# A change to a kernel

A Trainium2 kernel in raw Bass. Each change is traced through the code before it is run; then its result is given, and at the end why.

## The inputs

The reference program's inputs, by name, type and shape:

~~~text
x: float32 [4, 256, 64, 64]
L0_conv_qkv_w: float32 [768, 256, 1, 1]
L0_conv_qkv_g: float32 [768]
L0_conv_qkv_b: float32 [768]
L0_conv_qkv_m: float32 [768]
L0_conv_qkv_v: float32 [768]
L0_conv_proj_w: float32 [256, 256, 1, 1]
L0_conv_proj_g: float32 [256]
L0_conv_proj_b: float32 [256]
L0_conv_proj_m: float32 [256]
L0_conv_proj_v: float32 [256]
L0_conv_pe_w: float32 [256, 1, 7, 7]
L0_conv_pe_g: float32 [256]
L0_conv_pe_b: float32 [256]
L0_conv_pe_m: float32 [256]
L0_conv_pe_v: float32 [256]
L1_conv_w_off: float32 [27, 256, 3, 3]
L1_conv_b_off: float32 [27]
L1_conv_w_dcn: float32 [256, 256, 3, 3]
L1_conv_b_dcn: float32 [256]
~~~

## The kernel

This version passes the check below. Parts that the changes do not touch are left out, as marked.

~~~python
import numpy as np
import concourse.bass as bass
from concourse import mybir
from contextlib import ExitStack
F32 = mybir.dt.float32
F16 = mybir.dt.float16
I32 = mybir.dt.int32
ALU = mybir.AluOpType
ACT = mybir.ActivationFunctionType
AX = mybir.AxisListType
B, C, H, W = 4, 256, 64, 64
P = 128
KC = C // P
AREA = 4
NA = B * AREA
AN = H * W // AREA
HEADS, HD = 8, C // 8
HG, HQ = 2, 4
NT = AN // P
CH = AN // 512
# ... lines 21 to 23 left out
MS = 32.0
PAIRS = H // 2
TAPS = 9
GH, GW = H + 3, W + 4
REC = 2 * C
TE = 5
TCH = 8
# ... lines 31 to 33 left out
QB, KB, PEB, PJB = 0, 2, 4, 6
class Chain:
    def __init__(self, eng, sem, base=0):
        self.eng, self.sem, self.base, self.n = eng, sem, base, 0
    def did(self, ins):
        ins.then_inc(self.sem, 1)
        self.n += 1
        return self.n
    def wait(self, n=None):
        self.eng.wait_ge(self.sem, self.base + (self.n if n is None else n))
# ... lines 44 to 46 left out
def build(nc, xa, consts, bn, vbn, wq, wv, wp, toe, woff, boff, basep, wd, bd, out):
    top = ExitStack()
    with top:
        def sb(ctx, name, shape, dt=F32):
            return ctx.enter_context(nc.sbuf_tensor(name, shape, dt))
        def pb(ctx, name, shape, dt=F32):
            return ctx.enter_context(nc.psum_tensor(name, shape, dt))
        def sem(name):
            return top.enter_context(nc.semaphore(name))
# ... lines 56 to 59 left out
        tab = nc.dram_tensor("gather_table", (B * GH * GW, REC), F32).ap()
        cst = sb(top, "cst", [P, 3, P])
        ident, gavg, flip = cst[:, 0, :], cst[:, 1, :], cst[:, 2, :]
# ... lines 63 to 72 left out
        def groupnorm_table(dve, ch, s_mom, s_avg, s_var, s_std, psum):
# ... lines 74 to 79 left out
            dve.tensor_tensor(rst[:, :, :], grp[:, :, :, 1], tmp[:, :, :], ALU.subtract).then_inc(s_var, 1)
# ... lines 81 to 84 left out
            for b in range(B):
                for k in range(KC):
                    dst = gn[:, b * AREA:(b + 1) * AREA, :]
# ... lines 88 to 92 left out
        with ExitStack() as st:
# ... lines 94 to 103 left out
            with nc.Block() as block:
# ... lines 105 to 114 left out
                def _(dve):
# ... lines 116 to 121 left out
                    dve.tensor_scalar(bns[:, 3, :], bns[:, 3, :], BN_EPS, None, ALU.add).then_inc(s_bv, 1)
# ... lines 123 to 130 left out
                    first = ch.n
                    STEPS = AREA * KC * CH + KC
                    with dve.Fori(0, B) as b:
                        lp = Chain(dve, s_ch, b * STEPS + first)
                        for a in range(AREA):
                            dve.wait_ge(s_x[a % 2], b * 32 + (a // 2 + 1) * 16)
                            for k in range(KC):
                                for c in range(CH):
                                    lp.did(dve.bn_stats(bst[:, a, k, c, :], xs[:, a % 2, k, c * 512:(c + 1) * 512]))
                            lp.wait()
                            dve.sem_inc(s_used, 1)
                        for k in range(KC):
                            lp.did(dve.bn_aggr(grp[:, 0, k, :], bst[:, :, k, :, :]))
# ... lines 144 to 148 left out
                    ch2 = Chain(dve, s_ch, first + B * STEPS)
# ... lines 150 to 157 left out
                def _(pe):
                    pe.wait_ge(s_cst, 32)
                    pe.wait_ge(s_mom, 1)
                    pe.matmul(pst[:, :], gavg, mom[:, :, :, :].rearrange("p b k s -> p (b k s)"),
                              start=True, stop=True).then_inc(s_avg, 1)
        with ExitStack() as st:
            wqk = sb(st, "wqk", [P, KC, 4, P])
            wvs = sb(st, "wvs", [P, KC, C])
            vrow = sb(st, "vrow", [P, 4, C])
            vsc = sb(st, "vsc", [P, C])
            vsh = sb(st, "vsh", [P, C])
            ones = sb(st, "ones", [P, HD])
# ... lines 170 to 180 stand in the diff
            mrow = sb(st, "mrow", [HQ * NT, HG, P])
            mhi = sb(st, "mhi", [HQ * NT, HG, P], F16)
            mlo = sb(st, "mlo", [HQ * NT, HG, P], F16)
# ... lines 184 to 195 stand in the diff
            s_qk, s_qke = sem("s_qk"), sem("s_qk_evac")
            s_v = sem("s_v")
# ... lines 198 to 244 stand in the diff
                    sp.dma_start(wqk[:, :, :, :], wq).then_inc(s_w, 16)
                    sp.dma_start(wvs[:, :, :], wv).then_inc(s_w, 16)
                    sp.dma_start(vrow[:, :, :], vbn.unsqueeze(0).broadcast_to([P, 4, C])).then_inc(s_w, 16)
# ... lines 248 to 291 stand in the diff
                    sp.wait_ge(s_out, 16 * NA)
                    sp.wait_ge(s_vout, 16 * NA)
                @block.gpsimd
                def _(gp):
                    gp.memset(ones[:, :], 1.0).then_inc(s_ready, 1)
                    def normalise(j):
                        src = gn[:, j:j + 1, :] if isinstance(j, int) else gn[:, bass.ds(j, 1), :]
                        gp.tensor_copy(cur[:, :], src.rearrange("p a s -> p (a s)")).then_inc(s_cur, 1)
                        gp.wait_ge(s_cur, j + 1)
                        gp.wait_ge(s_xin, j * 16 + 16)
                        gp.sem_inc(s_gate, 1)
                        for k in range(KC):
                            gp.tensor_scalar(xn[:, k, :], xin[:, k, :], cur[:, 2 * k:2 * k + 1],
# ... lines 305 to 315 stand in the diff
                            gp.wait_ge(s_den, i * HG + g)
                        else:
                            gp.wait_ge(s_pa, i * (HG * ADDS * HP) + (g * ADDS * HP + (m - 2) * HP + h + 1))
# ... lines 319 to 325 stand in the diff
                                    gp.wait_ge(s_v, i * NT + NT)
# ... lines 327 to 357 stand in the diff
                        act.wait_ge(s_pv, i * (HG * NT) + ((g + 1) * NT + 1))
# ... lines 359 to 375 stand in the diff
                                for h in range(HQ):
                                    slot = m * HQ + h
                                    if not (first and g == 0 and m < 2):
                                        added(i, g, m, h)
                                    for c in range(CH):
                                        n = slot * CH + c
# ... lines 382 to 402 stand in the diff
                    ch.step(dve.reciprocal(vsh[:, :], vsc[:, :]))
                    ch.step(dve.tensor_tensor(vsc[:, :], vrow[:, 0, :], vsh[:, :], ALU.mult))
                    ch.step(dve.tensor_tensor(vrow[:, 2, :], vrow[:, 2, :], vsc[:, :], ALU.mult))
                    ch.did(dve.tensor_tensor(vsh[:, :], vrow[:, 1, :], vrow[:, 2, :], ALU.subtract))
                    for k in range(KC):
                        ch.did(dve.tensor_tensor(wvs[:, k, :], wvs[:, k, :], vsc[:, :], ALU.mult))
# ... lines 409 to 426 stand in the diff
                        dve.tensor_tensor(mlo[:, g, :], mrow[:, g, :], mhi[:, g, :], ALU.subtract).then_inc(s_ms, 1)
                    def add(i, g, m):
                        h = HQ - 1
                        dve.wait_ge(s_e, i * (HG * EXN) + (E0 + g * EXN + (m * HQ + h + 1) * CH))
                        if m == 1:
                            dve.wait_ge(s_den, i * HG + g)
                        else:
# ... lines 434 to 577 stand in the diff
        with ExitStack() as st:
            tb = [sb(st, f"toep{n}", [P, TCH, TE, P]) for n in range(2)]
            vc = sb(st, "vc", [P, 2, TCH, B, PAIRS])
            s_vc = sem("s_vc")
            pc = [pb(st, f"pc{n}", [P, 4, B, PAIRS]) for n in range(4)]
            s_va, s_t = sem("s_va"), [sem("s_t0"), sem("s_t1")]
            s_tp, s_te = sem("s_toep_mm"), sem("s_toep_evac")
            QUADS = 2 * TCH // 4
            with nc.Block() as block:
                @block.sync
                def _(sp):
                    for b in range(B):
                        sp.dma_start(va[:, b, :, :].rearrange("p (a t) c -> p a t c", a=AREA),
                                     v_d[b * AREA:(b + 1) * AREA].rearrange("a p t c -> p a t c")).then_inc(s_va, 16)
                    with sp.Fori(0, C // (2 * TCH)) as i:
                        for n in range(2):
                            sp.wait_ge(s_tp, i * QUADS + (n + 1) * QUADS // 2)
                            for r in range(2):
                                row = i * (2 * TCH * TE) + (r * C + n * TCH) * TE
                                src = bass.AP(toe.tensor, row * (2 * P), [[2, W], [2 * P, TCH * TE], [1, P]])
                                sp.dma_start(tb[n][W * r:W * r + W, :, :, :].rearrange("p c e w -> p (c e) w"),
                                             src).then_inc(s_t[n], 16)
                @block.tensor
                def _(pe):
                    pe.wait_ge(s_va, 16 * B)
                    pe.sem_inc(s_tp, QUADS)
                    with pe.Fori(0, C // (2 * TCH)) as i:
                        for q in range(QUADS):
# ... lines 606 to 609 left out
                            for c4 in range(4):
                                c = q * 4 + c4
                                for n, j in enumerate((0, -1, 1, -2, 2)):
                                    lo, hi = max(0, -j), PAIRS - max(0, j)
                                    mm = pe.matmul(
# ... lines 615 to 618 left out
                            mm.then_inc(s_tp, 1)
# ... lines 620 to 629 left out
                def evac(eng, copy, odd):
                    with eng.Fori(0, C // (2 * TCH)) as i:
                        for q in range(odd, QUADS, 2):
                            eng.wait_ge(s_tp, i * QUADS + QUADS + q + 1)
                            eng.wait_ge(s_te, i * QUADS + q + 4)
# ... lines 635 to 643 left out
        with ExitStack() as st:
# ... lines 645 to 662 left out
            with nc.Block() as block:
                @block.sync
                def _(sp):
# ... lines 666 to 675 left out
                    sp.wait_ge(s_x1o, 16 * NA)
# ... lines 677 to 685 left out
                def _(pe):
                    pe.wait_ge(s_w, 16)
                    with pe.Fori(0, NA) as i:
                        pe.wait_ge(s_pin, i + 1)
                        for k in range(KC):
                            for c in range(CH):
                                n = k * CH + c
                                pe.wait_ge(s_pes, i * NTL)
                                for t in range(4):
                                    mm = pe.transpose(ptr[n][:, t * P:(t + 1) * P],
                                                      pin[:, c * 4 + t, k * P:(k + 1) * P], flip)
                                mm.then_inc(s_tr, 1)
                        pe.wait_ge(s_y, i * NTL + NTL)
                        for o in range(KC):
                            for c in range(CH):
                                pe.wait_ge(s_pje, i * NTL)
                                for k in range(KC):
                                    mm = pe.matmul(ppj[o * CH + c][:, :], wpj[:, k, o, :],
                                                   y[:, k, c * 512:(c + 1) * 512], start=k == 0, stop=k == KC - 1)
                                mm.then_inc(s_pj, 1)
# ... lines 706 to 728 left out
                def _(dve):
                    with dve.Fori(0, NA) as i:
                        dve.wait_ge(s_in, i * 32 + 32)
                        dve.wait_ge(s_pj, i * NTL)
                        for n in range(NTL):
# ... lines 734 to 736 left out
                            dve.tensor_tensor(y[:, k, sl], pes[:, k, sl], ya[:, k, sl], ALU.add).then_inc(s_y, 1)
                        dve.wait_ge(s_x1o, i * 16)
                        for n in range(NTL):
# ... lines 740 to 742 left out
                            dve.tensor_tensor(x1[:, k, sl], pj[:, k, sl], xr[:, k, sl], ALU.add).then_inc(s_x1, 1)
# ... lines 744 to 752 left out
                    dve.wait_ge(s_ch, NA)
# ... lines 754 to 763 left out
        with ExitStack() as st:
# ... lines 765 to 796 left out
            with nc.Block() as block:
                @block.sync
                def _(sp):
# ... lines 800 to 804 left out
                    for b in range(B):
                        for yy in (0, GH - 1):
                            sp.dma_start(t4[b, yy, :, :], zero[0:GW, :]).then_inc(s_zd, 16)
                        sp.dma_start(t4[b, 1, 2:2 + W, 0:C], zero[0:W, 0:C]).then_inc(s_zd, 16)
                        sp.dma_start(t4[b, GH - 2, 2:2 + W, C:REC], zero[0:W, 0:C]).then_inc(s_zd, 16)
                        for x in (0, 1, GW - 2, GW - 1):
                            sp.dma_start(t4[b, 1:GH - 1, x, :], zero[0:GH - 2, :]).then_inc(s_zd, 16)
                    with sp.Fori(0, B) as b:
                        for a in range(AREA):
# ... lines 814 to 818 left out
                            for r in range(2):
                                for up in range(2):
                                    first = ((16 * a + r + 1 + up) * GW + 2) * REC + (0 if up else C)
                                    dst = bass.AP(tab.tensor, b * (GH * GW * REC) + first,
                                                  [[REC, W], [2 * GW * REC, NT], [1, C]])
                                    sp.dma_start(dst, pix[W * r:W * r + W, :, :]).then_inc(s_tab, 16)
                    sp.wait_ge(s_tab, 16 * 4 * NA)
                    sp.wait_ge(s_zd, 16 * 8 * B)
                @block.gpsimd
                def _(gp):
# ... lines 829 to 833 left out
                    with gp.Fori(0, B) as b:
# ... lines 835 to 838 left out
                        for a in range(AREA):
# ... lines 840 to 842 left out
                            for k in range(KC):
                                gp.tensor_scalar(xq[:, k, :], xin[:, k, :], cur[:, 2 * k:2 * k + 1],
                                                 cur[:, 2 * k + 1:2 * k + 2], ALU.mult, ALU.add).then_inc(s_xq, 1)
# ... lines 846 to 1121 left out
    ch = np.arange(C)
# ... lines 1123 to 1145 left out
    ident = np.eye(P, dtype=np.float32)
# ... lines 1147 to 1173 left out
~~~

## The check

Each version is built for the chip and then run in the instruction-level simulator with its race detector on. The run must end, and the outputs must be finite and agree with the reference within bounds. A version can fail by a data race, a semaphore race, a deadlock, NaN or inf, wrong values, a read of memory that it has not written, or a refusal by the build. The simulator fills memory that was never written with NaN and refuses most reads of bytes that still belong to an earlier tile. The race detector takes semaphore waits and drains, with what follows from them, as order. Queue order serves between TensorE's matmuls and transposes, except in the row-tile case below; on another engine it does not order a compute instruction's write after an earlier compute instruction's read, whatever the distance. It also counts as data races, when nothing orders them, two engines on one PSUM bank and 32-partition quadrant, reads included; two matmuls from different row tiles of one tiling mode into one bank and quadrant; and two Pool instructions in which different Q7 cores both read or both write the same 16 partitions, the cores being counted from each operand's start partition. A wait on an engine's compute instruction covers its earlier compute instructions. Most reads of SBUF or PSUM bytes last written under another tensor's name are refused, padding included.

## Change 1, to the kernel above

~~~diff
--- before.py
+++ after.py
@@ -170,11 +170,11 @@
             xin = sb(st, "xin", [P, KC, AN])
             cur = sb(st, "cur", [P, 4])
             xn = sb(st, "xn", [P, KC, AN])
-            qkf = sb(st, "qkf", [P, 4, AN])
-            qkh = sb(st, "qkh", [P, 4, AN], F16)
-            qkl = sb(st, "qkl", [P, 4, AN], F16)
-            qs = sb(st, "qs", [98, HG, HQ, AN], F16)
-            ks = sb(st, "ks", [98, HG, HQ, AN], F16)
+            qkf = sb(st, "qkf", [P, 2, AN])
+            qkh = sb(st, "qkh", [P, 2, AN], F16)
+            qkl = sb(st, "qkl", [P, 2, AN], F16)
+            qs2 = sb(st, "qs", [98, 2, HG, HQ, AN], F16)
+            ks2 = sb(st, "ks", [98, 2, HG, HQ, AN], F16)
             vt = sb(st, "vt", [P, NT, C])
             nmx = sb(st, "nmx", [P, HG, HQ * NT, CH])
             nm = sb(st, "nm", [P, HG, HQ * NT])
@@ -184,12 +184,13 @@
             pr = sb(st, "pr", [P, 2, HQ, AN])
             psum = sb(st, "psum", [P, HG, HQ, AN])
             num = sb(st, "num", [P, CH, 512])
-            dnm = sb(st, "dnm", [P, CH, 512])
+            rcp = sb(st, "rcp", [P, NT * HQ])
+            rbc = sb(st, "rbc", [P, NT * HQ, HD])
             yo = sb(st, "yo", [P, HG, CH, 512])
             ering = [pb(st, f"ering{n}", [P, 512]) for n in range(2)]
             mring = [pb(st, f"mring{n}", [P, 512]) for n in range(2)]
+            wring = [pb(st, f"wring{n}", [P, 512]) for n in range(2)]
             acc = pb(st, "acc", [P, CH, 512])
-            den = pb(st, "den", [P, CH, 512])
             s_w = sem("s_w")
             s_ready = sem("s_setup_done")
             s_xin, s_cur, s_xn = sem("s_xin"), sem("s_cur"), sem("s_xn")
@@ -198,47 +199,46 @@
             s_hl = sem("s_hilo")
             s_stk = [sem("s_stacked0"), sem("s_stacked1")]
             s_mm = sem("s_max_scores")
-            s_mf = sem("s_mring_read_by_dve")
+            s_mf = sem("s_max_taken")
+            s_ve, s_tt = sem("s_v_evac"), sem("s_max_transpose_read")
             s_nm, s_mt, s_ms = sem("s_nm"), sem("s_max_transposed"), sem("s_max_split")
             s_mrow = [sem("s_maxrow0"), sem("s_maxrow1")]
             s_s, s_e, s_pv = sem("s_scores"), sem("s_exp"), sem("s_pv")
-            s_fin, s_rl, s_yo = sem("s_acc_copied"), sem("s_recip"), sem("s_yo")
+            s_fin, s_yo = sem("s_acc_copied"), sem("s_yo")
             s_out, s_vout = sem("s_att_out"), sem("s_v_out")
             s_pn, s_dv = sem("s_pool_norm"), sem("s_dve_chain2")
             s_pa, s_da = sem("s_added_by_pool"), sem("s_added_by_dve")
-            s_den, s_dn = sem("s_den"), sem("s_den_copied")
+            s_den, s_rc = sem("s_den"), sem("s_recip")
+            s_rb, s_rt = sem("s_recip_broadcast"), sem("s_recip_transposed")
             s_vs = sem("s_vstd")
-            QKN = 4 * CH
+            QKN = 2 * CH
             MXN = HQ * NT * CH
             EXN = NT * HQ * CH
-            DSLOT = 3
-            QSLOTS = 5
-            FIRST_MAX = (7, 8)
+            V_AT = (1, 5)
+            DSLOT = 6
+            RSLOT = DSLOT + 3
+            QK_AT = ((RSLOT + 2, RSLOT + 6), (0, 4))
+            M_END = NT * HQ - 4
             SLOTS = NT * HQ
             HP = HQ - 1
             ADDS = NT - 1
             STK = 16 * 6 * HQ
             E0 = 1024
-            U_V, U_M1 = 0, NT
-            U_T1 = U_M1 + MXN
-            U_QK = U_T1 + 1
-            U_M0 = U_QK + QKN
-            U_T0 = U_M0 + MXN
-            USES = U_T0 + 1
-            READS = USES - QKN
-            AHEAD = MXN + 1
-            def reads(i, use):
-                return i * READS + (AHEAD + (use if use < U_QK else use - QKN) + 1)
+            def mcount(j, g, n):
+                return j * (HG * MXN) + (g * MXN + n)
+            def qcount(j, g, n):
+                return j * (2 * QKN) + (g * QKN + 2 * n)
             def share(slot, first, last, n):
                 if not first <= slot < last:
                     return range(0)
                 k = last - first
                 return range(n * (slot - first) // k, n * (slot - first + 1) // k)
             def over_areas(eng, body):
-                body(0, True, False)
-                with eng.Fori(1, NA - 1) as i:
-                    body(i, False, False)
-                body(NA - 1, False, True)
+                body(0, 0, True, False)
+                with eng.Fori(1, NA - 2, 2) as i:
+                    body(i, 1, False, False)
+                    body(i + 1, 0, False, False)
+                body(NA - 1, 1, False, True)
             with nc.Block() as block:
                 @block.sync
                 def _(sp):
@@ -248,44 +248,42 @@
                     def load_x(j):
                         src = xa[j:j + 1] if isinstance(j, int) else xa[bass.ds(j, 1)]
                         sp.dma_start(xin[:, :, :], src.rearrange("a p k n -> p (a k) n")).then_inc(s_xin, 16)
-                    def stack(j, g):
+                    def stack(j, odd, g):
                         sp.wait_ge(s_hl, j * 4 + (2 * g + 2))
                         for h in range(HQ):
                             rows = slice(HD * h, HD * h + HD)
-                            q, k = 2 * g, 2 * g + 1
-                            for dst, r, src, t in ((qs, 0, qkh, q), (qs, 1, qkl, q), (qs, 2, qkh, q),
-                                                   (ks, 0, qkh, k), (ks, 1, qkh, k), (ks, 2, qkl, k)):
-                                sp.dma_start(dst[HD * r:HD * r + HD, g, h, :], src[rows, t, :]
+                            for dst, r, src, t in ((qs2, 0, qkh, 0), (qs2, 1, qkl, 0), (qs2, 2, qkh, 0),
+                                                   (ks2, 0, qkh, 1), (ks2, 1, qkh, 1), (ks2, 2, qkl, 1)):
+                                sp.dma_start(dst[HD * r:HD * r + HD, odd, g, h, :], src[rows, t, :]
                                              ).then_inc(s_stk[g], 16)
-                    def max_rows(j, g):
+                    def max_rows(j, odd, g):
                         sp.wait_ge(s_ms, j * (2 * HG) + (2 * g + 2))
                         for r, src in ((96, mhi), (97, mlo)):
-                            sp.dma_start(qs[r:r + 1, g, :, :].rearrange("o h n -> o (h n)"),
+                            sp.dma_start(qs2[r:r + 1, odd, g, :, :].rearrange("o h n -> o (h n)"),
                                          src[:, g, :]).then_inc(s_mrow[g], 16)
                     def store(dst, j, src, done):
                         to = dst[j:j + 1] if isinstance(j, int) else dst[bass.ds(j, 1)]
                         sp.dma_start(to.rearrange("a p t c -> p (a t) c"), src).then_inc(done, 16)
                     yo_all = yo[:, :, :, :].rearrange("p g c n -> p g (c n)")
-                    def body(i, first, last):
-                        if not first:
-                            sp.wait_ge(s_pv, i * (HG * NT) + 1)
-                        stack(i, 1)
+                    def body(i, odd, first, last):
                         if not last:
                             sp.wait_ge(s_xn, i + 1)
                             load_x(i + 1)
-                        sp.wait_ge(s_mf, reads(i, U_V + NT - 1))
+                        sp.wait_ge(s_ve, i * NT + NT)
                         store(v_d, i, vt[:, :, :], s_vout)
                         if not first:
                             sp.wait_ge(s_yo, i * (HG * CH))
                             store(ya_d, i - 1, yo_all, s_out)
-                        max_rows(i, 1)
                         if not last:
-                            sp.wait_ge(s_pv, i * (HG * NT) + (NT + 1))
-                            stack(i + 1, 0)
-                            max_rows(i + 1, 0)
+                            stack(i + 1, 1 - odd, 0)
+                        max_rows(i, odd, 1)
+                        if not last:
+                            stack(i + 1, 1 - odd, 1)
+                            max_rows(i + 1, 1 - odd, 0)
                     load_x(0)
-                    stack(0, 0)
-                    max_rows(0, 0)
+                    stack(0, 0, 0)
+                    stack(0, 0, 1)
+                    max_rows(0, 0, 0)
                     over_areas(sp, body)
                     sp.wait_ge(s_yo, NA * HG * CH)
                     store(ya_d, NA - 1, yo_all, s_out)
@@ -305,11 +303,15 @@
                                              cur[:, 2 * k + 1:2 * k + 2], ALU.mult, ALU.add).then_inc(s_pn, 1)
                         gp.wait_ge(s_pn, j * KC + KC)
                         gp.sem_inc(s_xn, 1)
-                    def split(j, t):
-                        gp.wait_ge(s_qke, j * (2 * QKN) + (t + 1) * 2 * CH)
-                        gp.wait_ge(s_stk[t // 2], j * STK)
+                    def split(j, g):
+                        gp.wait_ge(s_qke, qcount(j, g, QKN))
+                        if g:
+                            gp.wait_ge(s_stk[0], j * STK + STK)
+                        elif not isinstance(j, int) or j:
+                            gp.wait_ge(s_stk[1], j * STK)
                         gp.sem_inc(s_gate, 1)
-                        gp.tensor_tensor(qkl[:, t, :], qkf[:, t, :], qkh[:, t, :], ALU.subtract).then_inc(s_hl, 1)
+                        for t in range(2):
+                            gp.tensor_tensor(qkl[:, t, :], qkf[:, t, :], qkh[:, t, :], ALU.subtract).then_inc(s_hl, 1)
                     def add(i, g, m, h):
                         gp.wait_ge(s_e, i * (HG * EXN) + (E0 + g * EXN + (m * HQ + h + 1) * CH))
                         if m == 1:
@@ -319,7 +321,7 @@
                         gp.sem_inc(s_gate, 1)
                         gp.tensor_tensor(psum[:, g, h, :], pr[:, 0, h, :] if m == 1 else psum[:, g, h, :],
                                          pr[:, m % 2, h, :], ALU.add).then_inc(s_pa, 1)
-                    def body(i, first, last):
+                    def body(i, odd, first, last):
                         for g in range(HG):
                             if not last:
                                 if g == 0:
@@ -327,31 +329,30 @@
                                     gp.sem_inc(s_gate, 1)
                                     normalise(i + 1)
                                 else:
-                                    split(i + 1, 0)
                                     split(i + 1, 1)
                             for m in range(1, NT):
                                 for h in range(HP):
                                     add(i, g, m, h)
-                                if m in (2, 3) and g and not last:
-                                    split(i + 1, m)
+                                if m == 3 and g == 0 and not last:
+                                    split(i + 1, 0)
                     normalise(0)
-                    for t in range(4):
-                        split(0, t)
+                    split(0, 0)
+                    split(0, 1)
                     over_areas(gp, body)
                 @block.scalar
                 def _(act):
                     act.sem_inc(s_e, E0)
                     act.wait_ge(s_vs, 1)
                     act.activation(vsc[:, :], vrow[:, 3, :], ACT.Sqrt).then_inc(s_vs, 1)
-                    def qk_evac(j, n):
+                    def qk_evac(j, g, n):
                         t, c = n // CH, n % CH
-                        act.wait_ge(s_qk, j * QKN + (n + 1))
-                        if c == 0:
-                            act.wait_ge(s_hl, j * 4)
-                            act.wait_ge(s_stk[t // 2], j * STK)
-                        col = (QB, KB, QB + 1, KB + 1)[t]
+                        act.wait_ge(s_qk, j * (2 * QKN) + (g * QKN + n + 1))
+                        if n == 0 and (g or not isinstance(j, int) or j):
+                            act.wait_ge(s_hl, j * 4 + 2 * g)
+                            act.wait_ge(s_stk[1 - g], j * STK + g * STK)
+                        col = (QB, KB)[t] + g
                         for dst in (qkf, qkh):
-                            act.activation(dst[:, t, c * 512:(c + 1) * 512], mring[(U_QK + n) % 2][:, :],
+                            act.activation(dst[:, t, c * 512:(c + 1) * 512], wring[(n + 1 - g) % 2][:, :],
                                            ACT.Identity, bias=bsh[:, col:col + 1], scale=bsc[:, col:col + 1]
                                            ).then_inc(s_qke, 1)
                     def copy_num(i, g):
@@ -359,17 +360,18 @@
                         act.wait_ge(s_yo, i * (HG * CH) + g * CH)
                         for c in range(CH):
                             act.copy(num[:, c, :], acc[:, c, :]).then_inc(s_fin, 1)
-                    def copy_den(i, g):
-                        act.wait_ge(s_den, i * HG + (g + 2))
-                        for c in range(CH):
-                            act.copy(dnm[:, c, :], den[:, c, :]).then_inc(s_dn, 1)
+                    def spread(i, g):
+                        act.wait_ge(s_rc, i * HG + (g + 1))
+                        act.wait_ge(s_rt, i * (HG * CH) + g * CH)
+                        act.copy(rbc[:, :, :], rcp[:, :].unsqueeze(2).broadcast_to([P, NT * HQ, HD])
+                                 ).then_inc(s_rb, 1)
                     def added(i, g, m, h):
                         done = m - 2 if m > 3 else (-1, 0, 1, 1)[m]
                         if h < HP:
                             act.wait_ge(s_pa, i * (HG * ADDS * HP) + (g * ADDS * HP + (done - 1) * HP + h + 1))
                         else:
                             act.wait_ge(s_da, i * (HG * ADDS) + (g * ADDS + done))
-                    def body(i, first, last):
+                    def body(i, odd, first, last):
                         for g in range(HG):
                             for m in range(NT):
                                 act.wait_ge(s_pv, i * (HG * NT) + (g * NT + m))
@@ -382,21 +384,22 @@
                                         act.wait_ge(s_s, i * (HG * EXN) + (g * EXN + n + 1))
                                         act.activation(pr[:, m % 2, h, c * 512:(c + 1) * 512], ering[n % 2][:, :],
                                                        ACT.Exp).then_inc(s_e, 1)
-                                    if slot in (1, DSLOT + 1) and not (first and g == 0):
+                                    if slot in (HQ, RSLOT - 1) and not (first and g == 0):
                                         before = (i, 0) if g else (i - 1, 1)
-                                        (copy_num if slot == 1 else copy_den)(*before)
-                                    if g == 1 and not last:
-                                        for n in share(slot, 0, QSLOTS, QKN):
-                                            qk_evac(i + 1, n)
-                    for n in range(QKN):
-                        qk_evac(0, n)
+                                        (copy_num if slot == HQ else spread)(*before)
+                                    if not last:
+                                        for n in share(slot, *QK_AT[g], QKN):
+                                            qk_evac(i + 1, g, n)
+                    for g in range(HG):
+                        for n in range(QKN):
+                            qk_evac(0, g, n)
                     over_areas(act, body)
                     copy_num(NA - 1, 1)
-                    copy_den(NA - 1, 1)
+                    spread(NA - 1, 1)
                 @block.vector
                 def _(dve):
                     ch = Chain(dve, s_dv)
-                    ch.did(dve.memset(ks[96:98, :, :, :], MS))
+                    ch.did(dve.memset(ks2[96:98, :, :, :, :], MS))
                     dve.wait_ge(s_w, 48)
                     dve.tensor_scalar(vrow[:, 3, :], vrow[:, 3, :], BN_EPS, None, ALU.add).then_inc(s_vs, 1)
                     dve.wait_ge(s_vs, 2)
@@ -409,18 +412,17 @@
                     ch.wait()
                     dve.sem_inc(s_ready, 1)
                     def max_chunk(j, g, n):
-                        u = U_M1 if g else U_M0
-                        dve.wait_ge(s_mm, j * (HG * MXN) + (g * MXN + n + 1))
-                        dve.tensor_reduce(nmx[:, g, n // CH, n % CH:n % CH + 1], mring[(u + n) % 2][:, :],
+                        dve.wait_ge(s_mm, mcount(j, g, n + 1))
+                        dve.tensor_reduce(nmx[:, g, n // CH, n % CH:n % CH + 1], mring[n % 2][:, :],
                                           AX.X, ALU.max, negate=True).then_inc(s_mf, 1)
-                    def max_end(j, g):
-                        u, i = (U_M1, j) if g else (U_M0, j - 1)
-                        dve.wait_ge(s_mf, reads(i, u + MXN - 1))
+                    def max_all(j, g):
+                        dve.wait_ge(s_mf, mcount(j, g, MXN))
                         dve.tensor_reduce(nm[:, g, :], nmx[:, g, :, :], AX.X, ALU.min).then_inc(s_nm, 1)
+                    def max_parts(j, g):
                         dve.wait_ge(s_mt, j * HG + (g + 1))
-                        dve.tensor_scalar(mrow[:, g, :], mring[(u + MXN) % 2][0:HQ * NT, 0:P], 1.0 / MS, None,
-                                          ALU.mult).then_inc(s_mf, 1)
-                        dve.wait_ge(s_mf, reads(i, u + MXN))
+                        dve.tensor_scalar(mrow[:, g, :], wring[1][0:HQ * NT, 0:P], 1.0 / MS, None,
+                                          ALU.mult).then_inc(s_tt, 1)
+                        dve.wait_ge(s_tt, j * HG + (g + 1))
                         dve.wait_ge(s_mrow[g], j * 32)
                         dve.tensor_copy(mhi[:, g, :], mrow[:, g, :]).then_inc(s_ms, 1)
                         dve.wait_ge(s_ms, j * (2 * HG) + (2 * g + 1))
@@ -434,144 +436,196 @@
                             dve.wait_ge(s_da, i * (HG * ADDS) + (g * ADDS + m - 1))
                         dve.tensor_tensor(psum[:, g, h, :], pr[:, 0, h, :] if m == 1 else psum[:, g, h, :],
                                           pr[:, m % 2, h, :], ALU.add).then_inc(s_da, 1)
+                    def recip(i, g):
+                        dve.wait_ge(s_den, i * HG + (g + 2))
+                        dve.wait_ge(s_rb, i * HG + g)
+                        dve.reciprocal(rcp[:, :], wring[0][:, 0:NT * HQ]).then_inc(s_rc, 1)
                     def divide(i, g):
-                        dve.wait_ge(s_dn, i * (HG * CH) + (g + 1) * CH)
                         dve.wait_ge(s_fin, i * (HG * CH) + (g + 1) * CH)
                         if g == 0:
                             dve.wait_ge(s_out, i * 16)
                         for c in range(CH):
-                            dve.reciprocal(dnm[:, c, :], dnm[:, c, :]).then_inc(s_rl, 1)
-                        for c in range(CH):
-                            dve.wait_ge(s_rl, i * (HG * CH) + (g * CH + c + 1))
-                            dve.tensor_tensor(yo[:, g, c, :], num[:, c, :], dnm[:, c, :], ALU.mult).then_inc(s_yo, 1)
-                    def body(i, first, last):
-                        dve.wait_ge(s_vout, i * 16)
-                        if not first:
-                            dve.wait_ge(s_pv, i * (HG * NT) + 1)
-                        for t in range(NT):
-                            dve.wait_ge(s_v, i * NT + (t + 1))
-                            dve.tensor_tensor(vt[:, t, :], mring[(U_V + t) % 2][:, 0:C], vsh[:, :], ALU.add
-                                              ).then_inc(s_mf, 1)
+                            dve.wait_ge(s_rt, i * (HG * CH) + (g * CH + c + 1))
+                            dve.tensor_tensor(yo[:, g, c, :], num[:, c, :], wring[1 - c][:, :], ALU.mult
+                                              ).then_inc(s_yo, 1)
+                    def body(i, odd, first, last):
                         for g in range(HG):
-                            if not (first and g == 0):
-                                divide(*((i, 0) if g else (i - 1, 1)))
+                            before = (i, 0) if g else (i - 1, 1)
                             for slot in range(SLOTS):
                                 if not (g and last):
-                                    for n in share(slot, FIRST_MAX[g], SLOTS - 1, MXN):
+                                    for n in share(slot, 0, M_END, MXN):
                                         max_chunk(i + g, 1 - g, n)
+                                    if slot == M_END - 1:
+                                        max_all(i + g, 1 - g)
+                                    if slot == M_END + 1:
+                                        max_parts(i + g, 1 - g)
+                                if g == 0:
+                                    if slot == V_AT[0]:
+                                        dve.wait_ge(s_vout, i * 16)
+                                    for t in share(slot, *V_AT, NT):
+                                        dve.wait_ge(s_v, i * NT + (t + 1))
+                                        if not first:
+                                            dve.wait_ge(s_pv, i * (HG * NT) + (t - NT + 2))
+                                        dve.tensor_tensor(vt[:, t, :], wring[t % 2][:, 0:C], vsh[:, :], ALU.add
+                                                          ).then_inc(s_ve, 1)
+                                if not (first and g == 0):
+                                    if slot == DSLOT + 1:
+                                        recip(*before)
+                                    if slot == RSLOT + 1:
+                                        divide(*before)
                                 if slot % HQ == 0 and slot // HQ >= 2:
                                     add(i, g, slot // HQ - 1)
-                            if not (g and last):
-                                max_end(i + g, 1 - g)
                             add(i, g, NT - 1)
                     for n in range(MXN):
                         max_chunk(0, 0, n)
-                    max_end(0, 0)
+                    max_all(0, 0)
+                    max_parts(0, 0)
                     over_areas(dve, body)
+                    recip(NA - 1, 1)
                     divide(NA - 1, 1)
                 @block.tensor
                 def _(pe):
                     pe.wait_ge(s_ready, 2)
                     pe.sem_inc(s_pv, 1)
                     pe.sem_inc(s_den, 1)
-                    def free(i, use):
-                        use -= 2
-                        if use < 0:
-                            pe.wait_ge(s_mf, reads(i, use))
-                        elif U_QK <= use < U_M0:
-                            pe.wait_ge(s_qke, (i + 1) * (2 * QKN) + (use - U_QK + 1) * 2)
-                        else:
-                            pe.wait_ge(s_mf, reads(i, use))
-                    def qk_tile(j, n):
+                    def qk_tile(j, g, n):
                         t, c = n // CH, n % CH
-                        if n == 0:
+                        if g == 0 and n == 0:
                             pe.wait_ge(s_xn, j + 1)
-                        if not (isinstance(j, int) and j == 0 and n < 2):
-                            free(j - 1, U_QK + n)
+                        if n >= 2:
+                            pe.wait_ge(s_qke, qcount(j, g, n - 1))
+                        elif g:
+                            pe.wait_ge(s_qke, qcount(j, 1, 0))
+                            if n == 1 and (not isinstance(j, int) or j):
+                                pe.wait_ge(s_tt, j * HG)
+                        elif not isinstance(j, int) or j > 1:
+                            pe.wait_ge(s_yo, j * (HG * CH) + (n - 1 - HG * CH))
                         for k in range(KC):
-                            mm = pe.matmul(mring[(U_QK + n) % 2][:, :], wqk[:, k, t, :],
+                            mm = pe.matmul(wring[(n + 1 - g) % 2][:, :], wqk[:, k, 2 * g + t, :],
                                            xn[:, k, c * 512:(c + 1) * 512], start=k == 0, stop=k == KC - 1)
                         mm.then_inc(s_qk, 1)
-                    def v_tile(i, t):
-                        free(i, U_V + t)
+                    def v_tile(i, t, first):
+                        if t >= 2:
+                            pe.wait_ge(s_ve, i * NT + (t - 1))
+                        elif t == 1:
+                            pe.wait_ge(s_tt, i * HG + 1)
+                        elif not first:
+                            pe.wait_ge(s_yo, i * (HG * CH) - CH)
                         for k in range(KC):
-                            mm = pe.matmul(mring[(U_V + t) % 2][:, 0:C], xn[:, k, t * P:(t + 1) * P], wvs[:, k, :],
+                            mm = pe.matmul(wring[t % 2][:, 0:C], xn[:, k, t * P:(t + 1) * P], wvs[:, k, :],
                                            start=k == 0, stop=k == KC - 1)
                         mm.then_inc(s_v, 1)
-                    def max_unit(j, g, n):
+                    def max_unit(j, odd, g, n):
                         h, t, c = n // (NT * CH), n // CH % NT, n % CH
-                        u, i = (U_M1, j) if g else (U_M0, j - 1)
                         if n == 0:
                             pe.wait_ge(s_stk[g], j * STK + STK)
-                        free(i, u + n)
-                        pe.matmul(mring[(u + n) % 2][:, :], qs[0:96, g, h, t * P:(t + 1) * P],
-                                  ks[0:96, g, h, c * 512:(c + 1) * 512], start=True, stop=True).then_inc(s_mm, 1)
-                    def max_transpose(j, g):
+                        if n >= 2 or g or not isinstance(j, int) or j:
+                            pe.wait_ge(s_mf, mcount(j, g, n - 1))
+                        pe.matmul(mring[n % 2][:, :], qs2[0:96, odd, g, h, t * P:(t + 1) * P],
+                                  ks2[0:96, odd, g, h, c * 512:(c + 1) * 512], start=True, stop=True).then_inc(s_mm, 1)
+                    def max_transpose(j, g, last):
                         pe.wait_ge(s_nm, j * HG + (g + 1))
-                        u = U_T1 if g else U_T0
-                        pe.transpose(mring[u % 2][0:HQ * NT, 0:P], nm[:, g, :], ident).then_inc(s_mt, 1)
-                    def scores(i, g, n):
+                        if g and not last:
+                            pe.wait_ge(s_qke, qcount(j + 1, 0, 3))
+                        elif isinstance(j, int) and j == 0:
+                            pe.wait_ge(s_qke, qcount(0, 1, QKN))
+                        else:
+                            pe.wait_ge(s_yo, j * (HG * CH) - (HG * CH - 1 if g == 0 else 1))
+                        pe.transpose(wring[1][0:HQ * NT, 0:P], nm[:, g, :], ident).then_inc(s_mt, 1)
+                    def scores(i, odd, g, n):
                         m, h, c = n // (HQ * CH), n // CH % HQ, n % CH
                         if n == 0:
                             pe.wait_ge(s_mrow[g], i * 32 + 32)
                         pe.wait_ge(s_e, i * (HG * EXN) + (E0 + g * EXN + n - 1))
-                        pe.matmul(ering[n % 2][:, :], ks[:, g, h, m * P:(m + 1) * P],
-                                  qs[:, g, h, c * 512:(c + 1) * 512], start=True, stop=True).then_inc(s_s, 1)
+                        pe.matmul(ering[n % 2][:, :], ks2[:, odd, g, h, m * P:(m + 1) * P],
+                                  qs2[:, odd, g, h, c * 512:(c + 1) * 512], start=True, stop=True).then_inc(s_s, 1)
                     def weigh(i, g, m, c):
                         if c == 0:
                             pe.wait_ge(s_e, i * (HG * EXN) + (E0 + g * EXN + (m + 1) * HQ * CH))
-                            if m == 0:
-                                pe.wait_ge(s_fin, i * (HG * CH) + g * CH)
-                                if g == 0:
-                                    pe.wait_ge(s_mf, reads(i, U_V + NT - 1))
+                            if m == 0 and g == 0:
+                                pe.wait_ge(s_ve, i * NT + NT)
+                        if m == 0 and (g or not isinstance(i, int) or i):
+                            pe.wait_ge(s_fin, i * (HG * CH) + (g * CH + c + 1 - CH))
                         for h in range(HQ):
                             mm = pe.matmul(acc[HD * h:HD * h + HD, c, :], vt[:, m, P * g + HD * h:P * g + HD * h + HD],
                                            pr[:, m % 2, h, c * 512:(c + 1) * 512],
                                            start=m == 0, stop=m == NT - 1, tile_position=(0, HD * h))
                         if c == CH - 1:
                             mm.then_inc(s_pv, 1)
-                    def denominators(i, g):
+                    def denominators(i, g, last):
                         pe.wait_ge(s_pa, i * (HG * ADDS * HP) + (g + 1) * ADDS * HP)
                         pe.wait_ge(s_da, i * (HG * ADDS) + (g + 1) * ADDS)
-                        pe.wait_ge(s_dn, i * (HG * CH) + g * CH)
+                        if g:
+                            if last:
+                                pe.wait_ge(s_yo, i * (HG * CH) + CH)
+                            else:
+                                pe.wait_ge(s_ve, i * NT + (2 * NT - 1))
+                        elif last:
+                            pe.wait_ge(s_yo, i * (HG * CH))
+                        else:
+                            pe.wait_ge(s_qke, qcount(i + 1, 1, 3))
+                        for t in range(NT):
+                            for h in range(HQ):
+                                mm = pe.matmul(wring[0][:, t * HQ + h:t * HQ + h + 1],
+                                               psum[:, g, h, t * P:(t + 1) * P], ones[:, 0:1], start=True, stop=True)
+                        mm.then_inc(s_den, 1)
+                    def transpose_back(i, g, last):
+                        pe.wait_ge(s_rb, i * HG + (g + 1))
+                        if g:
+                            if not last:
+                                pe.wait_ge(s_ve, i * NT + 2 * NT)
+                        elif last:
+                            pe.wait_ge(s_tt, i * HG + 2)
+                        else:
+                            pe.wait_ge(s_qke, qcount(i + 1, 1, 4))
+                        pe.wait_ge(s_rc, i * HG + (g + 1))
                         for c in range(CH):
-                            for h in range(HQ):
-                                mm = pe.matmul(den[HD * h:HD * h + HD, c, :], ones[:, :],
-                                               psum[:, g, h, c * 512:(c + 1) * 512],
-                                               start=True, stop=True, tile_position=(0, HD * h))
-                        mm.then_inc(s_den, 1)
-                    def body(i, first, last):
+                            for t in range(4):
+                                mm = pe.transpose(wring[1 - c][:, t * P:(t + 1) * P],
+                                                  rbc[:, (4 * c + t) * HQ:(4 * c + t + 1) * HQ, :].rearrange(
+                                                      "p h d -> p (h d)"), ident)
+                            mm.then_inc(s_rt, 1)
+                    def body(i, odd, first, last):
                         for g in range(HG):
+                            before = (i, 0) if g else (i - 1, 1)
                             for slot in range(SLOTS):
                                 m, h = slot // HQ, slot % HQ
-                                units = list(() if g and last else share(slot, FIRST_MAX[g], SLOTS - 1, MXN))
+                                units = list(() if g and last else share(slot, 0, M_END, MXN))
                                 for c in range(CH):
-                                    scores(i, g, slot * CH + c)
+                                    scores(i, odd, g, slot * CH + c)
                                     if c < len(units):
-                                        max_unit(i + g, 1 - g, units[c])
+                                        max_unit(i + g, odd if g == 0 else 1 - odd, 1 - g, units[c])
                                 if g == 0:
-                                    for t in share(slot, 0, 4, NT):
-                                        v_tile(i, t)
-                                elif not last:
-                                    for n in share(slot, 0, QSLOTS, QKN):
-                                        qk_tile(i + 1, n)
-                                if slot == DSLOT and not (first and g == 0):
-                                    denominators(*((i, 0) if g else (i - 1, 1)))
-                                if m and h % 2:
-                                    weigh(i, g, m - 1, h // 2)
+                                    for t in share(slot, *V_AT, NT):
+                                        v_tile(i, t, first)
+                                if not (first and g == 0):
+                                    if slot == DSLOT:
+                                        denominators(*before, g and last)
+                                    if slot == RSLOT:
+                                        transpose_back(*before, g and last)
+                                if not last:
+                                    for n in share(slot, *QK_AT[g], QKN):
+                                        qk_tile(i + 1, g, n)
+                                if h % 2:
+                                    if m:
+                                        weigh(i, g, m - 1, h // 2)
+                                    elif not (first and g == 0):
+                                        weigh(*before, NT - 1, h // 2)
                                 for n in units[CH:]:
-                                    max_unit(i + g, 1 - g, n)
-                            for c in range(CH):
-                                weigh(i, g, NT - 1, c)
-                                if c == 0 and not (g and last):
-                                    max_transpose(i + g, 1 - g)
-                    for n in range(QKN):
-                        qk_tile(0, n)
+                                    max_unit(i + g, odd if g == 0 else 1 - odd, 1 - g, n)
+                                if slot == M_END and not (g and last):
+                                    max_transpose(i + g, 1 - g, last)
+                    for g in range(HG):
+                        for n in range(QKN):
+                            qk_tile(0, g, n)
                     for n in range(MXN):
-                        max_unit(0, 0, n)
-                    max_transpose(0, 0)
+                        max_unit(0, 0, 0, n)
+                    max_transpose(0, 0, False)
                     over_areas(pe, body)
-                    denominators(NA - 1, 1)
+                    for c in range(CH):
+                        weigh(NA - 1, 1, NT - 1, c)
+                    denominators(NA - 1, 1, True)
+                    transpose_back(NA - 1, 1, True)
         keep = ExitStack()
         top.enter_context(keep)
         va = sb(keep, "va", [P, B, PAIRS, C])
~~~

### Trace

1. The hunks in order.
 - Buffers: `qkf`, `qkh`, `qkl` shrink from 4 to 2 slots. `qs2`/`ks2` gain a two-deep axis, `rcp`/`rbc` replace `dnm`, and two `wring` banks replace `den`.
 - Names and constants: `QKN` goes from `4 * CH` to `2 * CH`. `V_AT`, `RSLOT`, `QK_AT`, `M_END`, `mcount` and `qcount` are new, and `reads` is gone. `over_areas` steps by two.
 - SP: `stack`, `max_rows` and `body` take `odd`, with both stacks one area ahead.
 - Pool: `split` handles one head group, with `qcount` waits.
 - ACT: `qk_evac(j, g, n)` reads `wring`; `spread` replaces `copy_den`.
 - DVE: maxima, V evacuation, `recip` and `divide` move to `mring`/`wring`.
 - PE: QK tiles, V tiles, max transpose, denominators and `transpose_back` share `wring`.

2. Constants: CH=2, NT=8, HQ=4, HG=2, NA=16, QKN=4, MXN=EXN=64, SLOTS=32, M_END=28, DSLOT=6, RSLOT=9, QK_AT=((11,15),(0,4)). `over_areas` gives 0, then pairs (1,2) to (13,14), then 15. Parities are 0,1,0,…,0,1, so areas and parity agree.

3. Space. The PSUM banks are `ering` 2, `mring` 2, `wring` 2 and `acc` 2, eight in all, which fits. The SBUF tiles of this block come per partition to about 199 KiB (`qs2` and `ks2` 32 KiB each, `pr` 32, `psum` 32, the rest about 71). The Trainium skill gives about 208 KiB usable. The outer tiles on left-out lines are not countable; the printed `cst` is 1.5 KiB. Nothing printed exceeds the limit.

4. Are V tiles in `wring` guarded? The tile t=0 of area i overwrites bank 0, last read by `divide(i-1, 0)`. `divide` has then made 4(i-1)+2 = 4i-2 increments, and the wait is `i * (HG * CH) - CH` = 4i-2. The tile t=1 follows `max_transpose(i, 0)`, whose read is increment 2i+1 of `s_tt`, as waited. Later tiles wait `s_ve` for t-2. This closes.

5. Are denominators and the transposes back guarded? `denominators(i-1, 1)` waits `s_ve` at 8(i-1)+15 = 8i+7, tile 6 in bank 0. `transpose_back` waits 8i+8, tile 7 in bank 1, and `s_rc` for bank 0. For the final call, `s_yo` at 62 covers both reads of `divide(15, 0)`. These close by count. The waits on `s_qke` in the g=0 branches need the next step.

6. How many increments does `s_qke` receive? `qk_evac` runs `for dst in (qkf, qkh):` with `.then_inc(s_qke, 1)`, so each n gives 2. Each group has n = 0..3, so 8 per group and 16 per area. `s_qk`, with one increment per tile, is waited at `j * (2 * QKN) + (g * QKN + n + 1)`: 8 per area, 4 per group, correct.

7. What does `qcount` return? It is `j * (2 * QKN) + (g * QKN + 2 * n)` = 8j + 4g + 2n. The end of (0,0) is `qcount(0, 0, 4)` = 8, correct. The start of (0,1) is `qcount(0, 1, 0)` = 4, where the real count is 8. The end of (0,1) gives 12 against 16, and the start of area 1 gives 8 against 16. The former 4 tiles per area with QKN=8 made `j * (2 * QKN)` 16; the halved QKN makes it 8. The helper under-counts for every g=1 and every j>0.

8. Does a consumer depend on it alone? First trip on PE, banks `(n + 1 - g) % 2`:
 - (0,0) n=0: bank 1, no wait. n=1: bank 0, no wait.
 - n=2: bank 1, waits `s_qke` ≥ 2, so evac 0 is done.
 - n=3: bank 0, waits ≥ 4, so evac 1 is done.
 - (0,1) n=0: bank 0, the `elif g:` branch waits `qcount(0, 1, 0)` = 4, which n=3 already met.
 Bank 0 still holds tile n=3 of group 0. ACT reads it only after `s_qk` ≥ 4, by two activations that bring `s_qke` to 7 and 8. PE issues the next matmul into bank 0 with `start=k == 0` without any wait for 8.

9. Could another wait order that pair? PE's first waits are `s_ready` ≥ 2 and `s_xn` ≥ 1, both before tile 0. The n=1 extra wait `s_tt` is skipped for j=0. ACT's `s_hl` and `s_stk` waits stand in front of its own group-1 evacuation, not in front of PE. Nothing orders PE's write after ACT's read of `wring[0]`. They are two engines on one bank and all four quadrants, which the Trainium skill's PSUM page says the hardware does not arbitrate. The finding holds on every schedule as a missing order.

10. Does Pool meet the same fault? `split(0, 1)` waits `qcount(0, 1, 4)` = 12, meaning group 1's n=0 and n=1. It then reads `qkf[:, 1, :]` and `qkh[:, 1, :]`, written by n=2 and n=3 at increments 13 to 16. The `s_stk[0]` wait covers group-0 stacks only. That is a second unordered pair, write then read. `split(i + 1, 0)` at i=0 waits 16 where the end of (1,0) is 24, so it can run before any evacuation of area 1.

11. Can the short count hang anything? All these waits are too low, so they release early. The evacuation's own waits, `s_hl` at 4j+2g and `s_stk` at STK multiples (384), match 4 and 384 increments per area and group. No cycle follows from the count.

12. Remaining places, briefly. `qs2`/`ks2` parity: `stack(i + 1, 1 - odd, 0)` writes the other half from the one being scored. `ks2[96:98]` is filled by one memset over both parities, and the `qs2` rows 96 and 97 by `max_rows`. `mring` maxima wait `mcount(j, g, n - 1)`, two behind, right at 64 per group. `rcp` has 32 columns, each written by `reciprocal` from the 32 matmul columns of `wring[0]`. `acc` waits `s_fin` at 4i+2g+c-1, matching the copy of the previous group. These close.

13. Weighing: the missing order on `wring[0]` is met in the setup phase, before any area body, and the Pool split race follows soon after. Wrong values could result too, but the detector should object to the unordered PE write against the ACT read first. The forecast is a data race in PSUM from `qcount`.

Verdict before the run: it fails with a data race (chance of passing: 3 in 100).

### Result

The version failed with a data race.

~~~text
PsumBankConflict: PSUM bank conflict (core 0): Activation READ(wring0) and the earlier PE WRITE(wring0) both use PSUM bank 4, partitions 0-31, and nothing orders them: the earlier instruction is PE instruction #10 and engine Activation is only synchronized with PE instructions through #9.
Prior Instruction I-6302 :  PE Matmult wait:S[s_qk_evac]>=4 out=[dt.float32@wring0_set:[[512, 128], [1, 512]]] in=[dt.float32@xn_set:[[2048, 128], [1, 512]], dt.float32@wqk_set+256:[[1024, 128], [1, 128]]] start_tensor_calc=True stop_tensor_calc=False tile_size=(128, 128) tile_position=(0, 0) 
Current Instruction I-1690 : ACT Activation wait:S[s_qk]>=4 out=[dt.float32@qkf_set+1536:[[2048, 128], [1, 512]]] in=[dt.float32@wring0_set:[[512, 128], [1, 512]], dt.float32@bsh_set+2:[[8, 128], [1, 1]], dt.float32@bsc_set+2:[[8, 128], [1, 1]], 0] func=ActivationFunctionType.Identity  update:S[s_qk_evac]++1
~~~

## Trying a fix

Steps 6 to 9 found it: PE's `S[s_qk_evac]>=4` is `qcount(0, 1, 0)` for group 1's first tile (`wqk_set+256`), where 8 is owed; Activation's read (`qkf_set+1536`) is group 0's n=3. `qcount` must count two per tile. Mending it there also cures `split`, from step 10.

~~~diff
--- before.py
+++ after.py
@@ -228,5 +228,5 @@
                 return j * (HG * MXN) + (g * MXN + n)
             def qcount(j, g, n):
-                return j * (2 * QKN) + (g * QKN + 2 * n)
+                return j * (4 * QKN) + (g * (2 * QKN) + 2 * n)
             def share(slot, first, last, n):
                 if not first <= slot < last:
~~~

`qcount` becomes 16j + 8g + 2n, so group 1's first tile waits for 8, `split(0, 1)` for 16, and `denominators` and `transpose_back` for evacuations 2 and 3 of group 1. Higher waits could deadlock, but each awaited evacuation precedes its consumer without needing it, and no wait exceeds 16 per area. `s_qk` keeps its correct 8 per area. Space is unchanged. A hidden fault on left-out lines or in the new `wring` rotation remains the main risk. Chance of passing: 86 in 100.

The patched version passed the check.

The pass confirms that `qcount` was the fault and that the printed space fits; it shows no deadlock from the higher waits. The patched version was not run on a chip. The patch cures the order: each wait now names the evacuations it needs. It gives up only the early starts that were the race, and keeps all of the change. The halves for PE and for Pool's `split` sit in one line, so no run tested them apart.

## Why change 1 failed

The rule is in the check's text and in the Trainium skill's PSUM page: two engines on one bank and quadrant must be ordered. Before the change `free` waited `(i + 1) * (2 * QKN) + (use - U_QK + 1) * 2`, where `QKN` covered both groups, so every QK tile from an area's third on waited for the evacuation two tiles back, across the group boundary too. That page says that such collisions raise an error and corrupt reads, so a chip is exposed to harm.

The trace in hindsight. Steps 6 to 9 decided it, and the run showed exactly the pair of step 8.

One false phrase is in step 7: "The former 4 tiles per area with QKN=8". The old `QKN = 4 * CH` is 8 tiles per area, four t with two chunks each; the 16 increments that the step derives are right.

Step 10 is also false where it says that `split(i + 1, 0)` at i=0 "can run before any evacuation of area 1". Pool's `add(0, 0, 3, 2)` stands before that split and waits `s_e` for the exponentials through slot 14. ACT issues the evacuations n=0 to n=2 of (1,0) in slots 11 to 13, so that wait covers them. Only n=3, issued after the exponentials of slot 14, was left unordered, so the fault there is real but smaller.

Step 10's second fault, Pool's early `split`, was not reached in the first run. The patched version lacks it: `qcount` there gives 16 for the end of (0,1) and 24 for the end of (1,0). Step 3 left the outer tiles open on left-out lines; both versions got past the build, which settles that space doubt.

To carry over. When a constant that counts tiles is redefined from per-area to per-group, recompute every helper built on it against the real increments per tile, group and area, starting with the first group boundary where a bank is reused.
